# A change to a kernel

A Trainium2 kernel in Tile for eight cores. Each change is traced through the code before it is run; then its result is given, and at the end why.

## The inputs

From the reference program:

~~~python
kernel_name = 'mk_xattn_ffn_d1_seqx_r4_b990bf'
~~~

The reference program's inputs, by name, type and shape, before any split over the cores:

~~~text
x: bfloat16 [4, 512, 512]
ctx_2048: bfloat16 [4, 1024, 512]
L0_xattn_Wq: bfloat16 [512, 512]
L0_xattn_Wg: bfloat16 [512, 512]
L0_xattn_bg: bfloat16 [512]
L0_xattn_Wkv: bfloat16 [1024, 512]
L0_xattn_Wo: bfloat16 [512, 512]
L0_ffn_Wr: bfloat16 [512, 8]
L0_ffn_We: bfloat16 [8, 512, 512]
L0_ffn_be: bfloat16 [8, 512]
~~~

## The kernel

This version passes the check below.

~~~python
import contextlib
from concourse import bass, mybir
from concourse.libnrt import (
    PhysicalAddress,
    get_dma_mask_from_physical,
    logical_to_physical_core_id,
)
BF = mybir.dt.bfloat16
F32 = mybir.dt.float32
AF = mybir.ActivationFunctionType
ALU = mybir.AluOpType
WARM = 16
EPS2_HI = 134.0 * 2.0**-26
def input_shard_spec():
    return {
        "x": (("core_a", "core_b"), "hbm", None),
        "ctx_2048": (("core_a", "core_b"), "hbm", None),
    }
def kernel(tc, ins, outs):
    ET = mybir.EngineType
    with tc.manual_schedule(engines={ET.PE, ET.Activation, ET.DVE, ET.SP, ET.Pool}):
        _body(tc, ins, outs)
def _body(tc, ins, outs):
    nc = tc.nc
    out = outs[0]
    x, ctx = ins["x"], ins["ctx_2048"]
    Wq, Wg, bg = ins["L0_xattn_Wq"], ins["L0_xattn_Wg"], ins["L0_xattn_bg"]
    Wkv, Wo = ins["L0_xattn_Wkv"], ins["L0_xattn_Wo"]
    Wr, We, be = ins["L0_ffn_Wr"], ins["L0_ffn_We"], ins["L0_ffn_be"]
    groups = [list(range(8))]
    with (
        tc.sbuf_pool(name="const", bufs=1) as cp,
        tc.sbuf_pool(name="work", bufs=2) as wp,
        tc.psum_pool(name="ps", bufs=4) as pp,
        contextlib.ExitStack() as es,
    ):
        def mm_tile(shape, name):
            return pp.tile(shape, F32, tag="mm", bufs=4, name=name)
        def tp_tile(shape, name, dt=BF):
            return pp.tile(shape, dt, tag="tp", bufs=2, name=name)
        wkT = cp.tile([128, 4, 512], BF, name="wkT")
        wvT = cp.tile([128, 4, 512], BF, name="wvT")
        wqT = cp.tile([128, 4, 512], BF, name="wqT")
        wgT = cp.tile([128, 4, 512], BF, name="wgT")
        xT = cp.tile([128, 4, 256], BF, name="xT")
        woT = cp.tile([128, 4, 512], BF, name="woT")
        ctxT = cp.tile([128, 4, 512], BF, name="ctxT")
        ctx_sb = cp.tile([128, 4, 512], BF, name="ctx_sb")
        x_sb = cp.tile([128, 2, 512], BF, name="x_sb")
        wo_sb = cp.tile([128, 4, 512], BF, name="wo_sb")
        we_sb = [cp.tile([128, 4, 512], BF, name=f"we_sb{e}") for e in range(8)]
        wr_sb = cp.tile([128, 4, 8], BF, name="wr_sb")
        be_sb = cp.tile([16, 512], BF, name="be_sb")
        bg4 = cp.tile([4, 128], BF, name="bg4")
        def rows(ap):
            return ap.rearrange("(j p) d -> p j d", p=128)
        def load_T(dst, src, r0, r1, d0=0):
            nc.sync.dma_start(out=dst[:, :, d0 : d0 + r1 - r0], in_=src[r0:r1, :], transpose=True)
        ctx_r = rows(ctx[0])
        nc.sync.dma_start(out=ctx_sb[:, 0, :], in_=ctx_r[:, 0, :])
        nc.scalar.dma_start(out=ctx_sb[:, 1, :], in_=ctx_r[:, 1, :])
        load_T(wkT, Wkv, 0, 256)
        load_T(wkT, Wkv, 256, 512, 256)
        load_T(wvT, Wkv, 512, 1024)
        load_T(xT, x[0], 0, 256)
        load_T(wqT, Wq, 0, 512)
        load_T(wgT, Wg, 0, 512)
        load_T(woT, Wo, 0, 512)
        nc.sync.dma_start(out=wo_sb[:], in_=rows(Wo))
        def load_expert(e, after=None):
            ld = nc.sync.dma_start(out=we_sb[e][:], in_=rows(We[e]))
            if after is not None:
                tc.add_manual_dep(
                    ld.ins, after.ins.name,
                    mybir.DependencyInfo(mybir.DependencyClass.Sync, mybir.DependencyReason.DATA),
                    reason="the exchange goes first on the DMA engines")
        ident = cp.tile([128, 128], BF, name="ident")
        ones = cp.tile([128, 128], BF, name="ones")
        mhalf = cp.tile([128, 1], F32, name="mhalf")
        nc.vector.memset(ones[:], 1.0)
        nc.vector.memset(mhalf[:], -0.5)
        nc.gpsimd.affine_select(
            out=ident[:], in_=ones[:], compare_op=ALU.is_equal, fill=0.0, base=0,
            pattern=[[-1, 128]], channel_multiplier=1,
        )
        nc.gpsimd.dma_start(out=ctx_sb[:, 2:4, :], in_=ctx_r[:, 2:4, :])
        bd = cp.tile([128, 4, 128], BF, name="bd")
        ksc = cp.tile([128, 64], BF, name="ksc")
        nc.vector.memset(ksc[:], 0.0)
        nc.vector.memset(bd[:], 0.0)
        eps_p = cp.tile([2, 32], BF, name="eps_p")
        nc.vector.memset(eps_p[:], 2e-6 - EPS2_HI)
        nc.vector.memset(eps_p[0:1, :], EPS2_HI)
        va = [cp.tile([128, 16, 33], BF, name=f"va{s}") for s in range(4)]
        for s in range(4):
            nc.gpsimd.memset(va[s][:, :, 32:33], 1.0)
        nmean_w = cp.tile([128, 128], BF, name="nmean_w")
        nc.vector.memset(nmean_w[:], -1.0 / 512.0)
        mean_w = cp.tile([128, 1], BF, name="mean_w")
        nc.vector.memset(mean_w[:], 1.0 / 512.0)
        wrx = cp.tile([128, 4, 18], BF, name="wrx")
        nc.vector.memset(wrx[:, :, 8:9], 1.0 / 512.0)
        nc.vector.memset(wrx[:, :, 17:18], 0.0)
        nc.gpsimd.memset(be_sb[:], 0.0)
        nc.sync.dma_start(out=be_sb[0:8, :], in_=be[:, :])
        nc.gpsimd.dma_start(out=x_sb[:, 0, :], in_=rows(x[0])[:, 0, :])
        hsel = cp.tile([16, 16, 32], BF, name="hsel")
        nc.gpsimd.tensor_copy(out=hsel[:], in_=ident[0:16, 0:16].unsqueeze(2).to_broadcast([16, 16, 32]))
        sel = cp.tile([16, 8, 128], BF, name="sel")
        nc.gpsimd.tensor_copy(out=sel[:], in_=ident[0:16, 8:16].unsqueeze(2).to_broadcast([16, 8, 128]))
        nc.gpsimd.dma_start(out=x_sb[:, 1, :], in_=rows(x[0])[:, 1, :])
        warm = mm_tile([128, 128], "warm")
        for _ in range(WARM):
            nc.tensor.matmul(warm[:], lhsT=ones[:], rhs=ones[:], start=True, stop=True)
        dve_pid = nc.vector.partition_id()
        def evac(eng, dst, src):
            if eng == "v":
                nc.vector.tensor_copy(out=dst, in_=src)
            else:
                nc.scalar.copy(out=dst, in_=src)
        def transpose_rows(src, dst, eng):
            ps = tp_tile([128, 4, 128], "tp_ps")
            for dt in range(4):
                nc.tensor.transpose(ps[:, dt, :], src[:, dt * 128 : dt * 128 + 128], ident[:])
            evac(eng, dst, ps[:])
        chunks = [(0, 0, 256), (0, 256, 256), (1, 0, 256), (1, 256, 64), (1, 320, 64), (1, 384, 64), (1, 448, 64)]
        sends = [(0, 0, 256), (1, 0, 256), (2, 0, 128), (2, 128, 128)] + [(c, 0, n) for c, (t, f0, n) in enumerate(chunks) if c > 2]
        mark = cp.tile([128, 1], F32, name="mark")
        kva = cp.tile([128, 8, 132], BF, name="kva")
        allr = [cp.tile([128, 8, n], BF, name=f"allr{c}") for c, (t, f0, n) in enumerate(chunks)]
        kvpool = tc.psum_pool(name="kvpool", bufs=1)
        kp_ = kvpool.__enter__()
        kvps = kp_.tile([128, 4, 33], F32, name="kvps")
        def k_mm(s, kp=None, f0=0, n=512):
            kp = kp or mm_tile([128, 512], "kp")
            for dt in range(4):
                nc.tensor.matmul(
                    kp[:, f0 : f0 + n], lhsT=ctxT[:, dt, s * 128 : s * 128 + 128], rhs=wkT[:, dt, f0 : f0 + n],
                    start=dt == 0, stop=dt == 3)
            return kp
        def k_exp(kp):
            ek = wp.tile([128, 512], BF, name="ek")
            nc.scalar.activation(ek[:], kp[:], AF.Exp)
            return ek
        def k_ev(kp):
            return k_phi(kp, k_exp(kp))
        def k_phi(kp, ek):
            rk = wp.tile([128, 512], BF, name="rk")
            nc.vector.tensor_scalar(out=rk[:], in0=ek[:], scalar1=1.0, scalar2=None, op0=ALU.min)
            kf = wp.tile([128, 512], BF, name="kf", bufs=4)
            nc.vector.scalar_tensor_tensor(out=kf[:], in0=kp[:], scalar=0.0, in1=rk[:], op0=ALU.max, op1=ALU.add)
            return kf
        def v_tile(s):
            vp = mm_tile([128, 16, 32], "vp")
            for dt in range(4):
                nc.tensor.matmul(vp[:], lhsT=ctxT[:, dt, s * 128 : s * 128 + 128], rhs=wvT[:, dt, :], start=dt == 0, stop=dt == 3)
            nc.scalar.copy(out=va[s][:, :, 0:32], in_=vp[:])
        def kv_acc(s, kf):
            for g in range(4):
                for j in range(4):
                    h = 4 * g + j
                    nc.tensor.matmul(
                        kvps[32 * j : 32 * j + 32, g, :], lhsT=kf[:, h * 32 : h * 32 + 32], rhs=va[s][:, h, :],
                        start=(s == 0 and g == 0), stop=(s == 3), skip_group_check=True,
                    )
        mv = cp.tile([128, 2, 2], F32, name="mv")
        mr3 = cp.tile([128, 2, 3], BF, name="mr3")
        xcT = cp.tile([128, 4, 256], BF, name="xcT")
        xnT = cp.tile([128, 4, 256], BF, name="xnT")
        sums = cp.tile([128, 2], F32, name="sums")
        nmean = cp.tile([128, 1], F32, name="nmean")
        def mean_parts(t):
            nc.gpsimd.tensor_copy(out=mr3[:, t, 0:1], in_=mv[:, t, 0:1])
            nc.gpsimd.tensor_tensor(out=mr3[:, t, 1:2], in0=mv[:, t, 0:1], in1=mr3[:, t, 0:1], op=ALU.subtract)
        def rstd(t):
            with nc.allow_low_precision("rstd is a matmul operand"):
                nc.gpsimd.tensor_tensor(out=mr3[:, t, 2:3], in0=mv[:, t, 1:2], in1=mhalf[:], op=ALU.pow)
        def stats_dve(t):
            st = wp.tile([128, 6], F32, name="bn_st")
            nc.vector.bn_stats(out=st[:], in_=x_sb[:, t, :])
            nc.vector.bn_aggr(out=mv[:, t, :], in_=st[:])
            mean_parts(t)
            nc.gpsimd.tensor_scalar_add(mv[:, t, 1:2], mv[:, t, 1:2], 1e-5)
            rstd(t)
        def sum_act(t):
            junk = wp.tile([128, 512], BF, name="junk")
            nc.scalar.activation(junk[:], x_sb[:, t, :], AF.Identity, accum_out=sums[:, 0:1])
            nc.gpsimd.tensor_scalar(out=nmean[:], in0=sums[:, 0:1], scalar1=-1.0 / 512.0, scalar2=None, op0=ALU.mult)
            nc.gpsimd.tensor_scalar(out=mv[:, t, 0:1], in0=sums[:, 0:1], scalar1=1.0 / 512.0, scalar2=None, op0=ALU.mult)
            mean_parts(t)
        def var_act(t):
            junk = wp.tile([128, 512], BF, name="junk")
            nc.scalar.activation(junk[:], x_sb[:, t, :], AF.Square, bias=nmean[:], scale=1.0, accum_out=sums[:, 1:2])
            nc.gpsimd.tensor_scalar(
                out=mv[:, t, 1:2], in0=sums[:, 1:2], scalar1=1.0 / 512.0, scalar2=1e-5, op0=ALU.mult, op1=ALU.add)
            rstd(t)
        def spread_stats(t):
            sp = tp_tile([128, 2, 128], "sp", F32)
            for i in range(2):
                nc.tensor.matmul(sp[:, 0, :], lhsT=mr3[:, t, i : i + 1].to_broadcast([128, 128]), rhs=ident[:], start=i == 0, stop=i == 1)
            nc.tensor.matmul(sp[:, 1, :], lhsT=mr3[:, t, 2:3].to_broadcast([128, 128]), rhs=ident[:], start=True, stop=True)
            rb = wp.tile([128, 128], BF, name="rb")
            nc.scalar.copy(out=rb[:], in_=sp[:, 1, :])
            return sp, rb
        def normalize(t, sp_rb):
            sp, rb = sp_rb
            ts = slice(t * 128, t * 128 + 128)
            nc.vector.tensor_tensor(
                out=xcT[:, :, ts], in0=xT[:, :, ts], in1=sp[:, 0, :].unsqueeze(1).to_broadcast([128, 4, 128]), op=ALU.subtract)
            nc.vector.tensor_tensor(
                out=xnT[:, :, ts], in0=xcT[:, :, ts], in1=rb[:].unsqueeze(1).to_broadcast([128, 4, 128]), op=ALU.mult)
        transpose_rows(ctx_sb[:, 0, :], ctxT[:, :, 0:128], "v")
        transpose_rows(ctx_sb[:, 1, :], ctxT[:, :, 128:256], "a")
        kp0 = k_mm(0, None, 0, 256)
        transpose_rows(ctx_sb[:, 2, :], ctxT[:, :, 256:384], "v")
        kp1 = k_mm(1, None, 0, 256)
        transpose_rows(ctx_sb[:, 3, :], ctxT[:, :, 384:512], "a")
        stats_dve(0)
        kp2 = k_mm(2, None, 0, 256)
        k_mm(0, kp0, 256, 256)
        ek0 = k_exp(kp0)
        kf0 = k_phi(kp0, ek0)
        k_mm(1, kp1, 256, 256)
        ek1 = k_exp(kp1)
        kf1 = k_phi(kp1, ek1)
        nc.gpsimd.dma_start(out=wr_sb[:], in_=rows(Wr))
        sum_act(1)
        k_mm(2, kp2, 256, 256)
        ek2 = k_exp(kp2)
        kf2 = k_phi(kp2, ek2)
        var_act(1)
        nc.gpsimd.dma_start(out=bg4[:], in_=bg.rearrange("(g p) -> g p", p=128))
        nc.gpsimd.remote_dma_hostgen_rebase()
        kp3 = k_mm(3)
        ek3 = k_exp(kp3)
        n0 = spread_stats(0)
        normalize(0, n0)
        v_tile(0)
        kf3 = k_phi(kp3, ek3)
        v_tile(1)
        n1 = spread_stats(1)
        normalize(1, n1)
        v_tile(2)
        kv_acc(0, kf0)
        kv_acc(1, kf1)
        cps = tp_tile([128, 8], "cps", F32)
        for dt in range(4):
            nc.tensor.matmul(cps[:], lhsT=nmean_w[:], rhs=wr_sb[:, dt, :], start=dt == 0, stop=dt == 3)
        wrc = wp.tile([128, 4, 8], F32, name="wrc")
        nc.vector.tensor_tensor(
            out=wrc[:], in0=wr_sb[:], in1=cps[:].unsqueeze(1).to_broadcast([128, 4, 8]), op=ALU.add)
        nc.vector.tensor_copy(out=wrx[:, :, 0:8], in_=wrc[:])
        nc.vector.tensor_tensor(out=wrx[:, :, 9:17], in0=wrc[:], in1=wrx[:, :, 0:8], op=ALU.subtract)
        v_tile(3)
        kv_acc(2, kf2)
        bgT = cp.tile([128, 4], F32, name="bgT")
        bps = tp_tile([128, 4], "bps")
        nc.tensor.transpose(bps[:], bg4[:], ident[0:4, 0:4])
        nc.scalar.mul(bgT[:], bps[:], 0.5)
        qf = cp.tile([128, 4, 256], BF, name="qf")
        th = cp.tile([128, 4, 256], BF, name="th")
        def q_mm(g2, ggs, qp=None):
            qp = qp or mm_tile([128, 2, 256], "qp")
            for gg in ggs:
                g = g2 * 2 + gg
                for dt in range(4):
                    nc.tensor.matmul(qp[:, gg, :], lhsT=wqT[:, dt, g * 128 : g * 128 + 128], rhs=xnT[:, dt, :], start=dt == 0, stop=dt == 3)
            return qp
        def q_exp(qp):
            eq = wp.tile([128, 2, 256], BF, name="eq")
            nc.scalar.activation(eq[:], qp[:], AF.Exp)
            return eq
        def q_phi(g2, qp, eq):
            rq = wp.tile([128, 2, 256], BF, name="rq")
            nc.vector.tensor_scalar(out=rq[:], in0=eq[:], scalar1=1.0, scalar2=None, op0=ALU.min)
            nc.vector.scalar_tensor_tensor(out=qf[:, 2 * g2 : 2 * g2 + 2, :], in0=qp[:], scalar=0.0, in1=rq[:], op0=ALU.max, op1=ALU.add)
        def g_mm(g2, ggs, gp=None):
            gp = gp or mm_tile([128, 2, 256], "gp")
            for gg in ggs:
                for dt in range(4):
                    nc.tensor.matmul(
                        gp[:, gg, :], lhsT=wgT[:, dt, (g2 * 2 + gg) * 128 : (g2 * 2 + gg) * 128 + 128], rhs=xnT[:, dt, :],
                        start=dt == 0, stop=dt == 3)
            return gp
        def g_tanh(g, gp):
            nc.scalar.activation(th[:, g, :], gp[:, g % 2, :], AF.Tanh, bias=bgT[:, g : g + 1], scale=0.5)
        woc = cp.tile([128, 4, 512], BF, name="woc")
        def center(g, eng):
            if eng == "a":
                nc.scalar.activation(woc[:, g, :], woT[:, g, :], AF.Identity, bias=ncm[:, g, :], scale=1.0)
            else:
                e = nc.vector if eng == "v" else nc.gpsimd
                e.tensor_scalar(out=woc[:, g, :], in0=woT[:, g, :], scalar1=ws[:, g, 8:9], scalar2=None, op0=ALU.subtract)
        qp0 = q_mm(0, [0, 1])
        eq0 = q_exp(qp0)
        kv_acc(3, kf3)
        kvc = cp.tile([128, 4, 33], BF, name="kvc")
        nc.vector.tensor_copy(out=kvc[:], in_=kvps[:])
        kvpool.__exit__(None, None, None)
        cc = es.enter_context(tc.collective(
            replica_groups=groups, shared_outs=[kva[:]] + [a[:, 1:8, :] for a in allr], sems=1 + len(sends)))
        inc = cc.remote_dma_broadcast_einops(
            kva[:], kvc[:].rearrange("p g e -> p (g e)"), remote_sem=cc.sems[0], repeat="R p f -> S p R f")
        sent = nc.gpsimd.memset(mark[:], 0.0)
        cc.wait_inc(cc.sems[0], inc, acquire=[kva[:]])
        load_expert(0, sent)
        for e in range(1, 8):
            load_expert(e)
        qp1 = q_mm(1, [0, 1])
        eq1 = q_exp(qp1)
        q_phi(0, qp0, eq0)
        gp0 = g_mm(0, [0, 1])
        g_tanh(0, gp0)
        g_tanh(1, gp0)
        q_phi(1, qp1, eq1)
        wms = tp_tile([128, 4, 18], "wms", F32)
        for g in range(4):
            for o in range(4):
                nc.tensor.matmul(
                    wms[:, g, :], lhsT=wo_sb[:, o, g * 128 : g * 128 + 128], rhs=wrx[:, o, :],
                    start=g == 0 and o == 0, stop=o == 3, skip_group_check=True)
        ws = cp.tile([128, 4, 9], F32, name="ws")
        wow = cp.tile([128, 4, 18], BF, name="wow")
        ncm = cp.tile([128, 4, 1], F32, name="ncm")
        nc.vector.tensor_reduce(
            out=ws[:], in_=wms[:].rearrange("p g (k c) -> p g c k", k=2), axis=mybir.AxisListType.X, op=ALU.add)
        nc.gpsimd.tensor_scalar(out=ncm[:], in0=ws[:, :, 8:9], scalar1=-1.0, scalar2=None, op0=ALU.mult)
        nc.gpsimd.tensor_copy(out=wow[:, :, 0:9], in_=ws[:])
        nc.gpsimd.tensor_tensor(out=wow[:, :, 9:18], in0=ws[:], in1=wow[:, :, 0:9], op=ALU.subtract)
        center(0, "p")
        center(1, "a")
        gp1 = g_mm(1, [0, 1])
        g_tanh(2, gp1)
        center(3, "p")
        kvs = cp.tile([128, 4, 33], BF, name="kvs")
        pair = (dve_pid // 2) * 2
        nc.vector.tensor_tensor(
            out=kvs[:].rearrange("p g e -> p (g e)"), in0=kva[:, bass.ds(pair, 1), :].rearrange("p o f -> p (o f)"),
            in1=kva[:, bass.ds(pair + 1, 1), :].rearrange("p o f -> p (o f)"), op=ALU.add)
        for j in range(4):
            p = slice(32 * j, 32 * j + 32)
            nc.vector.tensor_scalar(
                out=ksc[p, j : j + 61 : 20], in0=kvs[p, :, 32:33].rearrange("p g o -> p (g o)"),
                scalar1=2.0, scalar2=None, op0=ALU.mult)
        for j in range(4):
            p = slice(32 * j, 32 * j + 32)
            evac("v", bd[p, :, 32 * j : 32 * j + 32], kvs[p, :, 0:32])
        oppool = tc.psum_pool(name="oppool", bufs=1)
        op_ = oppool.__enter__()
        ops = [op_.tile([128, 512], F32, name=f"op{t}") for t in range(2)]
        agT = cp.tile([128, 4, 256], BF, name="agT")
        def recip_z():
            dn = tp_tile([128, 2, 16], "dn", F32)
            nc.tensor.matmul(
                dn[:].rearrange("p t h -> p (t h)"), lhsT=ones[0:2, :], rhs=eps_p[:], start=True, stop=False, skip_group_check=True)
            for t in range(2):
                for g in range(4):
                    nc.tensor.matmul(
                        dn[:, t, :], lhsT=qf[:, g, t * 128 : t * 128 + 128], rhs=ksc[:, g * 16 : g * 16 + 16],
                        start=False, stop=g == 3, skip_group_check=True)
            zr = wp.tile([128, 2, 16], BF, name="zr")
            with nc.allow_low_precision("z is a matmul operand"):
                nc.vector.reciprocal(out=zr[:], in_=dn[:])
            return zr
        def transpose_z(zr):
            zps = tp_tile([16, 2, 128], "zps")
            for t in range(2):
                nc.tensor.transpose(zps[:, t, :], zr[:, t, :], ident[:])
            zT = wp.tile([16, 256], BF, name="zT")
            nc.scalar.copy(out=zT[:], in_=zps[:].rearrange("h t s -> h (t s)"))
            return zT
        def att_num(h):
            num = mm_tile([128, 2, 256], "num")
            for gg in range(2):
                nc.tensor.matmul(num[:, gg, :], lhsT=bd[:, 2 * h + gg, :], rhs=qf[:, 2 * h + gg, :], start=True, stop=True)
            return num
        def att_gate(h, num):
            tg = wp.tile([128, 2, 256], F32, name="tg")
            nc.vector.scalar_tensor_tensor(
                out=tg[:], in0=th[:, 2 * h : 2 * h + 2, :], scalar=1.0, in1=num[:], op0=ALU.add, op1=ALU.mult)
            return tg
        def att_gate_half(h, num, tg, gg):
            nc.vector.scalar_tensor_tensor(
                out=tg[:, gg, :], in0=th[:, 2 * h + gg, :], scalar=1.0, in1=num[:, gg, :], op0=ALU.add, op1=ALU.mult)
        def att_zb(h, zT):
            zb = mm_tile([128, 2, 256], "zb")
            for gg in range(2):
                g = 2 * h + gg
                nc.tensor.matmul(
                    zb[:, gg, :], lhsT=hsel[:, 4 * g : 4 * g + 4, :].rearrange("k h e -> k (h e)"), rhs=zT[:], start=True, stop=True)
            return zb
        def att_z(h, tg, zb):
            for t in range(2):
                ts = slice(t * 128, t * 128 + 128)
                nc.vector.tensor_tensor(out=agT[:, 2 * h : 2 * h + 2, ts], in0=tg[:, :, ts], in1=zb[:, :, ts], op=ALU.mult)
        x2ps = [op[:].rearrange("p (o s) -> p o s", s=128) for op in ops]
        x2Ts, lgs, rss, lgps, sqs = {}, {}, {}, {}, {}
        def lg_x(t):
            if t == 0:
                lg2 = tp_tile([128, 2, 18], "lg", F32)
                lgps[0], lgps[1] = lg2[:, 0, :], lg2[:, 1, :]
            for dt in range(4):
                nc.tensor.matmul(
                    lgps[t], lhsT=xT[:, dt, t * 128 : t * 128 + 128], rhs=wrx[:, dt, :],
                    start=t == 0 and dt == 0, stop=False, skip_group_check=True)
        def lg_a(t):
            for g in range(4):
                nc.tensor.matmul(
                    lgps[t], lhsT=agT[:, g, t * 128 : t * 128 + 128], rhs=wow[:, g, :],
                    start=False, stop=g == 3, skip_group_check=True)
        def x_part(t):
            nc.tensor.matmul(
                x2ps[t], lhsT=ident[:], rhs=xcT[:, :, t * 128 : t * 128 + 128], start=True, stop=False, skip_group_check=True)
        def o_proj(t, h):
            for o in range(4):
                for g in (2 * h, 2 * h + 1):
                    nc.tensor.matmul(
                        x2ps[t][:, o, :], lhsT=woc[:, g, o * 128 : o * 128 + 128], rhs=agT[:, g, t * 128 : t * 128 + 128],
                        start=False, stop=g == 3, skip_group_check=True)
        def x2_evac(t):
            x2T = wp.tile([128, 4, 128], BF, name="x2T")
            nc.scalar.copy(out=x2T[:], in_=x2ps[t])
            x2Ts[t] = x2T
        def square(t):
            sq = wp.tile([128, 4, 128], BF, name="sq")
            nc.vector.tensor_tensor(out=sq[:], in0=x2Ts[t][:], in1=x2Ts[t][:], op=ALU.mult)
            sqs[t] = sq
        def var(t):
            vps = tp_tile([128, 1], "vps", F32)
            for o in range(4):
                nc.tensor.matmul(vps[:], lhsT=sqs[t][:, o, :], rhs=mean_w[:], start=o == 0, stop=o == 3)
            ve = wp.tile([128, 1], F32, name="bn_ve")
            nc.vector.tensor_scalar_add(ve[:], vps[:], 1e-5)
            rs = wp.tile([128, 1], F32, name="bn_rs")
            nc.gpsimd.tensor_tensor(out=rs[:], in0=ve[:], in1=mhalf[:], op=ALU.pow)
            rss[t] = rs
        def residual(t):
            for o in range(4):
                nc.tensor.matmul(
                    ops[t][:, o * 128 : o * 128 + 128], lhsT=x2Ts[t][:, o, :], rhs=ident[:],
                    start=o == 0, stop=False, skip_group_check=True)
        zr = recip_z()
        x_part(0)
        num0 = att_num(0)
        tg0 = att_gate(0, num0)
        g_tanh(3, gp1)
        zT = transpose_z(zr)
        num1 = att_num(1)
        lg_x(0)
        lg_x(1)
        zb0 = att_zb(0, zT)
        tg1 = wp.tile([128, 2, 256], F32, name="tg")
        att_gate_half(1, num1, tg1, 0)
        att_z(0, tg0, zb0)
        zb1 = att_zb(1, zT)
        x_part(1)
        att_gate_half(1, num1, tg1, 1)
        att_z(1, tg1, zb1)
        center(2, "a")
        o_proj(0, 0)
        o_proj(1, 0)
        gts, gbs = {}, {}
        def router(t):
            lg = wp.tile([128, 9], F32, name="lgs")
            nc.vector.tensor_reduce(
                out=lg[:], in_=lgps[t].rearrange("p (k c) -> p c k", k=2), axis=mybir.AxisListType.X, op=ALU.add)
            lgs[t] = lg
            lg = lgs[t][:, 0:8]
            m8 = wp.tile([128, 8], F32, name="m8")
            nc.vector.max(out=m8[:], in_=lg)
            lc = wp.tile([128, 8], F32, name="lc")
            nc.vector.tensor_scalar(out=lc[:], in0=lg, scalar1=m8[:, 0:1], scalar2=None, op0=ALU.subtract)
            yield
            nc.vector.memset(m8[:, 2:8], 3.0e38)
            mr = wp.tile([128, 8], F32, name="mr")
            nc.vector.match_replace(out=mr[:], in_to_replace=m8[:], in_values=lg, imm_value=-3.0e38)
            yield
            rs = rss[t]
            ex = wp.tile([128, 8], F32, name="ex")
            nc.scalar.activation(ex[:], lc[:], AF.Exp, scale=rs[:])
            yield
            ge = wp.tile([128, 8], F32, name="ge")
            sm = wp.tile([128, 1], F32, name="sm")
            nc.vector.scalar_tensor_tensor(out=ge[:], in0=mr[:], scalar=-2.9e38, in1=ex[:], op0=ALU.is_lt, op1=ALU.mult, accum_out=sm[:])
            rsm = wp.tile([128, 1], F32, name="rsm")
            nc.vector.reciprocal(out=rsm[:], in_=sm[:])
            g16 = wp.tile([128, 16], BF, name="g16")
            gt = wp.tile([128, 8], F32, name="gt")
            nc.vector.tensor_scalar(out=g16[:, 0:8], in0=ge[:], scalar1=rsm[:], scalar2=None, op0=ALU.mult)
            nc.vector.tensor_scalar(out=g16[:, 8:16], in0=ge[:], scalar1=rsm[:], scalar2=rs[:], op0=ALU.mult, op1=ALU.mult)
            if t == 0:
                nc.vector.tensor_scalar(out=gt[:], in0=ge[:], scalar1=rsm[:], scalar2=rs[:], op0=ALU.mult, op1=ALU.mult)
            gts[t], gbs[t] = gt, g16
            yield
        def gates_tr():
            gtp = tp_tile([16, 2, 128], "gtp")
            for t in range(2):
                nc.tensor.transpose(gtp[:, t, :], gbs[t][:], ident[:])
            gT = wp.tile([16, 2, 128], BF, name="gT")
            nc.scalar.copy(out=gT[:], in_=gtp[:])
            for t in range(2):
                gTs[t] = gT[:, t, :]
        def bias_acc(t):
            nc.tensor.matmul(ops[t][:], lhsT=gTs[t], rhs=be_sb[:], start=False, stop=False, skip_group_check=True)
        g_dram = nc.dram_tensor([8, 128], BF)
        gTs, gbcs, gxs = {}, [cp.tile([128, 8, 128], BF, name=f"gbc{t}") for t in range(2)], {}
        def spread(t, e0, e1):
            gp = tp_tile([128, 4, 128], "gbp", F32)
            for e in range(e0, e1):
                nc.tensor.matmul(gp[:, e - e0, :], lhsT=sel[:, e, :], rhs=gTs[t], start=True, stop=True)
            nc.scalar.copy(out=gbcs[t][:, e0:e1, :], in_=gp[:, 0 : e1 - e0, :])
        def scale_in(t, e):
            gx = wp.tile([128, 4, 128], BF, name="gx", bufs=12)
            nc.vector.tensor_tensor(
                out=gx[:], in0=x2Ts[t][:], in1=gbcs[t][:, e, :].unsqueeze(1).to_broadcast([128, 4, 128]), op=ALU.mult)
            gxs[t, e] = gx
        def acc_mm(t, e, f0=0, n=512):
            for dt in range(4):
                nc.tensor.matmul(
                    ops[t][:, f0 : f0 + n], lhsT=gxs[t, e][:, dt, :], rhs=we_sb[e][:, dt, f0 : f0 + n],
                    start=False, stop=(e == 7 and dt == 3), skip_group_check=True)
        res = [a[:, 0, :] for a in allr]
        chain = []
        def exp_mm(e, between=None, at=3):
            ep = mm_tile([128, 512], "ep")
            for dt in range(4):
                if dt == at and between is not None:
                    between()
                nc.tensor.matmul(ep[:], lhsT=x2Ts[0][:, dt, :], rhs=we_sb[e][:, dt, :], start=dt == 0, stop=dt == 3)
            return ep
        def exp_evac(e, ep):
            acc = wp.tile([128, 512], F32, name="acc", bufs=3)
            nc.vector.scalar_tensor_tensor(
                out=acc[:], in0=ep[:], scalar=gts[0][:, e : e + 1], in1=chain[-1][:], op0=ALU.mult, op1=ALU.add)
            chain.append(acc)
        o_proj(0, 1)
        x2_evac(0)
        o_proj(1, 1)
        x2_evac(1)
        lg_a(0)
        lg_a(1)
        r0, r1 = router(0), router(1)
        square(0)
        next(r0)
        next(r0)
        ep0 = exp_mm(0, lambda: var(0))
        square(1)
        next(r1)
        next(r1)
        next(r0)
        residual(0)
        ep1 = exp_mm(1, lambda: var(1), at=1)
        next(r0)
        residual(1)
        next(r1)
        ep2 = exp_mm(2)
        next(r1)
        ep3 = exp_mm(3, gates_tr, at=2)
        nc.sync.dma_start(out=g_dram[:, :], in_=gTs[1][8:16, :])
        nc.sync.dma_start(out=gbcs[1][:], in_=g_dram[:, :].unsqueeze(0).to_broadcast([128, 8, 128]))
        acc = wp.tile([128, 512], F32, name="acc", bufs=3)
        nc.scalar.activation(acc[:], ep0[:], AF.Copy, scale=gts[0][:, 0:1])
        chain.append(acc)
        spread(0, 5, 8)
        bias_acc(0)
        bias_acc(1)
        exp_evac(1, ep1)
        for e in range(5, 8):
            scale_in(0, e)
        exp_evac(2, ep2)
        ep4 = exp_mm(4)
        acc1 = wp.tile([128, 384], F32, name="acc1")
        nc.scalar.activation(acc1[:], ops[1][:, 128:512], AF.Identity, bias=lgs[1][:, 8:9], scale=1.0)
        acc_mm(0, 5)
        exp_evac(3, ep3)
        acc_mm(0, 6)
        exp_evac(4, ep4)
        acc_mm(0, 7)
        for e in range(4):
            scale_in(1, e)
        for c in range(2):
            f = slice(256 * c, 256 * c + 256)
            nc.vector.scalar_tensor_tensor(
                out=res[c], in0=ops[0][:, f], scalar=lgs[0][:, 8:9], in1=chain[-1][:, f], op0=ALU.add, op1=ALU.add)
        for e in range(4, 8):
            scale_in(1, e)
        epb = mm_tile([128, 128], "epb")
        def last_mm(ep, e, f0, n):
            for dt in range(4):
                nc.tensor.matmul(
                    ep[:], lhsT=gxs[1, e][:, dt, :], rhs=we_sb[e][:, dt, f0 : f0 + n],
                    start=(e == 0 and dt == 0), stop=(e == 7 and dt == 3))
        for e in range(4):
            acc_mm(1, e, 0, 128)
            last_mm(epb, e, 128, 128)
        for e in range(4, 8):
            acc_mm(1, e, 0, 128)
        nc.vector.tensor_scalar(out=res[2][:, 0:128], in0=ops[1][:, 0:128], scalar1=lgs[1][:, 8:9], scalar2=None, op0=ALU.add)
        for e in range(4, 8):
            last_mm(epb, e, 128, 128)
        nc.vector.tensor_tensor(out=res[2][:, 128:256], in0=epb[:], in1=acc1[:, 0:128], op=ALU.add)
        for c in range(3, len(chunks)):
            _, f0, n = chunks[c]
            ep = mm_tile([128, n], "epl")
            for e in range(8):
                last_mm(ep, e, f0, n)
            nc.vector.tensor_tensor(out=res[c], in0=ep[:], in1=acc1[:, f0 - 128 : f0 - 128 + n], op=ALU.add)
        for arm in tc.SwitchCoreId([mybir.EngineType.Pool], n=512):
            rank = arm.logical % 8
            root = logical_to_physical_core_id(arm.logical - rank, arm.node_id_4, trn_type="TRN2")
            pa = PhysicalAddress.from_phys(root, node_id=arm.node_id_4)
            if rank:
                mask = get_dma_mask_from_physical(arm.pa.phys, root)
                for i, (c, f0, n) in enumerate(sends):
                    cc.remote_dma(allr[c][:, rank, f0 : f0 + n], res[c][:, f0 : f0 + n], remote_sem=cc.sems[1 + i],
                                  pid=pa.pnc, routing_id=pa.rid, dma_engine_mask=mask)
            else:
                cc.wait_entry_barrier(synchronizes=[a[:, 1:8, :] for a in allr])
                masks = [
                    get_dma_mask_from_physical(
                        logical_to_physical_core_id(arm.logical + r, arm.node_id_4, trn_type="TRN2"), root)
                    for r in range(1, 8)
                ]
                tot = sum(bin(m).count("1") for m in masks)
                for i, (c, f0, n) in enumerate(sends):
                    cc.wait_inc(cc.sems[1 + i], tot, acquire=[allr[c][:, 1:8, f0 : f0 + n]])
        es.close()
        o_r = out.rearrange("b (h t p) f -> p (b h) t f", h=2, t=2, p=128)
        pid = nc.partition_id()
        with tc.If(pid == 0):
            for c, (t, f0, n) in enumerate(chunks):
                nc.sync.dma_start(out=o_r[:, :, t, f0 : f0 + n], in_=allr[c][:])
        oppool.__exit__(None, None, None)
~~~

## The check

Each version is built for the chip and then run in the instruction-level simulator with its race detector on. The run must end, and the outputs must be finite and agree with the reference within bounds. A version can fail by a data race, a semaphore race, a deadlock, NaN or inf, wrong values, a read of memory that it has not written, or a refusal by the build. The simulator fills memory that was never written with NaN and refuses most reads of bytes that still belong to an earlier tile. Tile gives a tile its slot at its first write; tiles of one tag take their slots in the order in which the code first writes them, while other ready work may be reordered; a deadlock over slots is found when the kernel is built.

## Change 1, to the kernel above

~~~diff
--- before.py
+++ after.py
@@ -104,8 +104,6 @@
         nc.gpsimd.memset(be_sb[:], 0.0)
         nc.sync.dma_start(out=be_sb[0:8, :], in_=be[:, :])
         nc.gpsimd.dma_start(out=x_sb[:, 0, :], in_=rows(x[0])[:, 0, :])
-        hsel = cp.tile([16, 16, 32], BF, name="hsel")
-        nc.gpsimd.tensor_copy(out=hsel[:], in_=ident[0:16, 0:16].unsqueeze(2).to_broadcast([16, 16, 32]))
         sel = cp.tile([16, 8, 128], BF, name="sel")
         nc.gpsimd.tensor_copy(out=sel[:], in_=ident[0:16, 8:16].unsqueeze(2).to_broadcast([16, 8, 128]))
         nc.gpsimd.dma_start(out=x_sb[:, 1, :], in_=rows(x[0])[:, 1, :])
@@ -331,7 +329,6 @@
         center(1, "a")
         gp1 = g_mm(1, [0, 1])
         g_tanh(2, gp1)
-        center(3, "p")
         kvs = cp.tile([128, 4, 33], BF, name="kvs")
         pair = (dve_pid // 2) * 2
         nc.vector.tensor_tensor(
@@ -362,13 +359,6 @@
             with nc.allow_low_precision("z is a matmul operand"):
                 nc.vector.reciprocal(out=zr[:], in_=dn[:])
             return zr
-        def transpose_z(zr):
-            zps = tp_tile([16, 2, 128], "zps")
-            for t in range(2):
-                nc.tensor.transpose(zps[:, t, :], zr[:, t, :], ident[:])
-            zT = wp.tile([16, 256], BF, name="zT")
-            nc.scalar.copy(out=zT[:], in_=zps[:].rearrange("h t s -> h (t s)"))
-            return zT
         def att_num(h):
             num = mm_tile([128, 2, 256], "num")
             for gg in range(2):
@@ -379,15 +369,14 @@
             nc.vector.scalar_tensor_tensor(
                 out=tg[:], in0=th[:, 2 * h : 2 * h + 2, :], scalar=1.0, in1=num[:], op0=ALU.add, op1=ALU.mult)
             return tg
-        def att_gate_half(h, num, tg, gg):
-            nc.vector.scalar_tensor_tensor(
-                out=tg[:, gg, :], in0=th[:, 2 * h + gg, :], scalar=1.0, in1=num[:, gg, :], op0=ALU.add, op1=ALU.mult)
-        def att_zb(h, zT):
+        def att_zb(h, zr):
             zb = mm_tile([128, 2, 256], "zb")
-            for gg in range(2):
-                g = 2 * h + gg
-                nc.tensor.matmul(
-                    zb[:, gg, :], lhsT=hsel[:, 4 * g : 4 * g + 4, :].rearrange("k h e -> k (h e)"), rhs=zT[:], start=True, stop=True)
+            for t in range(2):
+                for gg in range(2):
+                    g = 2 * h + gg
+                    nc.tensor.matmul(
+                        zb[:, gg, t * 128 : t * 128 + 128],
+                        lhsT=zr[:, t, 4 * g : 4 * g + 4].unsqueeze(2).to_broadcast([128, 4, 32]), rhs=ident[:], start=True, stop=True)
             return zb
         def att_z(h, tg, zb):
             for t in range(2):
@@ -440,25 +429,23 @@
                     ops[t][:, o * 128 : o * 128 + 128], lhsT=x2Ts[t][:, o, :], rhs=ident[:],
                     start=o == 0, stop=False, skip_group_check=True)
         zr = recip_z()
-        x_part(0)
         num0 = att_num(0)
         tg0 = att_gate(0, num0)
+        num1 = att_num(1)
         g_tanh(3, gp1)
-        zT = transpose_z(zr)
-        num1 = att_num(1)
+        zb0 = att_zb(0, zr)
+        att_z(0, tg0, zb0)
+        zb1 = att_zb(1, zr)
+        x_part(0)
+        x_part(1)
+        tg1 = att_gate(1, num1)
+        att_z(1, tg1, zb1)
+        center(2, "a")
+        center(3, "a")
+        o_proj(0, 0)
+        o_proj(1, 0)
         lg_x(0)
         lg_x(1)
-        zb0 = att_zb(0, zT)
-        tg1 = wp.tile([128, 2, 256], F32, name="tg")
-        att_gate_half(1, num1, tg1, 0)
-        att_z(0, tg0, zb0)
-        zb1 = att_zb(1, zT)
-        x_part(1)
-        att_gate_half(1, num1, tg1, 1)
-        att_z(1, tg1, zb1)
-        center(2, "a")
-        o_proj(0, 0)
-        o_proj(1, 0)
         gts, gbs = {}, {}
         def router(t):
             lg = wp.tile([128, 9], F32, name="lgs")
~~~

### Trace

1. The diff, hunk by hunk.
 - Hunk 1 removes `hsel` (const pool, [16, 16, 32] BF) and its Pool copy from `ident`.
 - Hunk 2 removes `center(3, "p")`, a Pool write of `woc[:, 3, :]`.
 - Hunk 3 removes `transpose_z`: one "tp" PSUM tile, `zT` in the work pool, two PE transposes, one ACT copy.
 - Hunk 4 removes `att_gate_half`. `att_zb` now takes `zr` and issues four matmuls per "mm" tile, with `zr[:, t, 4 * g : 4 * g + 4].unsqueeze(2).to_broadcast([128, 4, 32])` as stationary and `ident[:]` as moving operand.
 - Hunk 5 reorders the calls: `num1` earlier, both `x_part` calls after `zb1`, a whole `att_gate(1, num1)`, `center(3, "a")` on ACT, and `lg_x` after the first `o_proj` pair.

2. Is any removed name still used? `hsel` was read only in the old `att_zb`, `zT` only as its argument, and `att_gate_half` and `transpose_z` only in the replaced call block. Both new calls, `att_zb(0, zr)` and `att_zb(1, zr)`, match the new signature. `tg1` comes from `att_gate`, which makes its own `wp.tile(..., name="tg")`. No name is left dangling.

3. What does the new `att_zb` compute? A matmul gives lhsT.T @ rhs, so `out[m, n] = sum_k lhsT[k, m] * ident[k, n] = lhsT[n, m]`. For t=0, h=0, gg=0, column m of the stationary operand is `zr[:, 0, m // 32]`, since 4 heads are each repeated 32 times. Hence `zb[m, 0, n] = z[token n, head m // 32]`. For t=1, h=1, gg=1: g=3, heads 12 to 15, output columns `zb[:, 1, 128:256]`.
 The old form selected `zT[4g + m // 32, token]` through `hsel`, where `zT` was `zr` transposed. Both carry the same bf16 value times 1.0 plus zeros. The feature layout also matches `bd`, whose blocks are `32 * j`. Values agree.

4. Are the operands legal? The stationary has 128 partitions and 4*32 = 128 columns, within the 128×128 array. The moving operand is [128, 128] BF and the output [128, 128] F32. Dim 0 of `zr[:, t, ...]` steps one row and the later steps are 1 and 0, inside the row, as the Trainium skill's SBUF page requires of an operand's partitions.
 Would the builder accept an unflattened [128, 4, 32] stationary against a two-dimensional output slice? The (4, 32) pair cannot be merged into one step, so three dimensions must go through. `spread_stats` hands over a zero-step stationary, but in two dimensions. For operand ranks that need not match, `v_tile` writes `vp[:]` of [128, 16, 32] from a flat `wvT[:, dt, :]`; that concerns output and moving operand only. The ISA form has room for several step/count pairs. No printed line refuses it, and none shows this exact form; a small doubt remains.
 `zr` is BF and `ident` is BF, so the dtypes match.

5. Four matmuls with `start=True` in one bank: can one destroy another's output? `zb` is 2*256*4 = 2048 bytes, one bank. The Trainium skill's PSUM page says `first_mm` clears the written-bits of the whole bank over the quadrants and leaves the data. Trips: (t=0, gg=0) writes columns 0..127, (0,1) 256..383, (1,0) 128..255, (1,1) 384..511. Each is a complete one-matmul group on disjoint columns, and nothing accumulates afterwards. All 512 columns are written before `att_z` reads them, so no NaN comes from here.

6. Who writes `zr` and `ident` before PE reads them? `nc.vector.reciprocal(out=zr[:], in_=dn[:])` writes all of `zr`, and `ident` comes from `affine_select`. Both are tile accesses that Tile tracks, so PE is ordered after DVE's write of `zr` and Pool's write of `ident`. `zr` has one allocation in a tag of two slots and stays live until `zb1`.

7. "mm" slots, four of them, in first-write order around the change: qp0, qp1, gp0, gp1, num0, num1, zb0, zb1, ep0.
 - num0 needs qp0 freed by `q_phi(0, ...)`, already emitted on DVE.
 - num1 needs qp1 freed by `q_phi(1, ...)`, emitted earlier.
 - zb0 needs gp0 freed by tanh 0 and 1.
 - zb1 needs gp1 freed by tanh 2 and 3, or num0 freed by `att_gate(0, num0)`. `g_tanh(3, gp1)` stands before both `att_zb` calls and needs only gp1 and `bgT`.
 - ep0 to ep3 take slots freed by then: num0 and num1 are read by the two gates, zb0 and zb1 by `att_z`. All of these stand earlier in the code.

 No cycle appears.

8. "tp" slots, two of them: wms, dn, then lg2 (zps gone), vps0, vps1, gtp. lg2 takes the slot of wms, freed by the `tensor_reduce` into `ws`. vps0 takes that of dn, freed by the reciprocal. lg2 stays until both routers have reduced it; meanwhile vps0 needs only the other slot. vps1 can take vps0's after `ve` reads it. Losing one tile from the sequence causes no wait on a later reader.

9. Do the four engine queues wait on each other under this order?
 - PE: dn, num0, num1, zb0, zb1, x_part(0), x_part(1), o_proj, lg_x.
 - DVE: reciprocal, gate 0, `att_z` 0, gate 1, `att_z` 1.
 - ACT: tanh 3, center 2, center 3, then `x2_evac(0)`.
 - Pool: `center(0, "p")`, later the `pow` of `var`.

 `att_z(0)` waits for zb0, which waits for the reciprocal. `o_proj(0, 0)` waits for `agT` and for `woc` 0 and 1. Every edge points back in program order.

10. Does the whole `att_gate(1, num1)` read finished data? It reads `th[:, 2:4, :]`: g=2 from `g_tanh(2, gp1)`, g=3 from `g_tanh(3, gp1)`, both earlier in the code. One operand is in PSUM and one in SBUF, which keeps VectorE within its single PSUM tensor input.

11. `center(3, "a")`: `activation(woc[:, 3, :], woT[:, 3, :], AF.Identity, bias=ncm[:, 3, :])`. `ncm` holds all four groups, from `ncm[:]` = -1 times `ws[:, :, 8:9]`; the bias is a [128, 1] F32 operand. woT + (-mean) equals the Pool subtraction. Its first reader is `o_proj(0, 1)` with g in (2, 3), issued later, and Tile orders it.

12. PSUM accumulation after the reorder. `x_part(t)` has `start=True` and covers all 512 columns of `ops[t]`; both stand before `o_proj(0, 0)` and `o_proj(1, 0)`, whose matmuls have `start=False` and add. PE matmuls complete in program order, as the Trainium skill's tensor-engine page states. `lg_x(0)` with dt=0 clears the bits of lg2; `lg_x(1)` then overwrites its own 18 columns with bits clear; `lg_a` comes after both. The sums stay right.
 The `ops` bank that `kvps` may have held is free after `kvc` copied it, far earlier.

13. Pool neighbours: the `sel` copy now follows the memset of `be_sb` and a DMA issue, and reads `ident` partitions 0..15. Tile orders it after `affine_select`. The collective's sends, waits and semaphores are untouched. SBUF use shrinks.

14. Weighing: every order, slot and value closes. The riskiest new access is the three-dimensional zero-step stationary read of `zr`. Its bytes are closed by `nc.vector.reciprocal(out=zr[:], in_=dn[:])`, its arithmetic by step 3; only builder acceptance of its shape is not shown by a line. The forecast is a pass, with a build refusal as the main alternative.

Verdict before the run: it passes the check (chance of passing: 91 in 100).

### Result

The version was refused by the build.

~~~text
AssertionError: matmul: the stationary operand (lhsT) lowers to [[32, 128], [1, 4], [0, 32]], which must be a [K, M] pattern with exactly one free dimension (got 3 dims including the partition dim); slice or rearrange lhsT so its free dims merge (the compiler back end: "RHS AP can only have one free dimension")
~~~

## Trying a fix

The message refuses a stationary operand with more than one free dimension. In `att_zb`, `zr[:, t, 4 * g : 4 * g + 4].unsqueeze(2).to_broadcast([128, 4, 32])` gives all three pairs: [32, 128] is the row of 2*16 elements over 128 partitions, [1, 4] the heads, [0, 32] the repeat. Steps 1 and 0 cannot merge. Step 4 saw this shape but left only a doubt. The change set it off by dropping `hsel`, whose stored repeats did merge. A repair must store the repeated reciprocals contiguously, so that four heads times 32 become 128 columns of step 1. `recip_z` is the place: one copy there serves all eight matmuls and keeps `transpose_z` gone. The stationary in `spread_stats` has one free dimension, so it needs no mending.

~~~diff
--- before.py
+++ after.py
@@ -359,5 +359,8 @@
             with nc.allow_low_precision("z is a matmul operand"):
                 nc.vector.reciprocal(out=zr[:], in_=dn[:])
-            return zr
+            zw = cp.tile([128, 32, 32], BF, name="zw")
+            nc.vector.tensor_copy(
+                out=zw[:], in_=zr[:].rearrange("p t h -> p (t h)").unsqueeze(2).to_broadcast([128, 32, 32]))
+            return zw
         def att_num(h):
             num = mm_tile([128, 2, 256], "num")
@@ -377,5 +380,6 @@
                     nc.tensor.matmul(
                         zb[:, gg, t * 128 : t * 128 + 128],
-                        lhsT=zr[:, t, 4 * g : 4 * g + 4].unsqueeze(2).to_broadcast([128, 4, 32]), rhs=ident[:], start=True, stop=True)
+                        lhsT=zr[:, 16 * t + 4 * g : 16 * t + 4 * g + 4, :].rearrange("k h e -> k (h e)"),
+                        rhs=ident[:], start=True, stop=True)
             return zb
         def att_z(h, tg, zb):
~~~

Each stationary slice is now four adjacent rows of 32 in `zw`, one run of 128 elements, as with the old `hsel` slice. Index 16t + 4g ends at 32 for t=1, g=3, so it stays inside. `zw` takes 2048 bytes per partition, the same as the removed `hsel` plus two slots of `zT`. The added DVE copy follows the reciprocal and precedes gate 0, closing no wait cycle. The main risk is a second fault in the reordered calls that the refusal hid. Chance of passing: 90 in 100.

The patched version passed the check.

The pass confirms that a stored, flattened stationary operand is accepted and that the reordered calls hold; the patched version was not run on a chip. The patch cures the fault for the check. It gives up reading the repeats straight from `zr`: `zw` and one more DVE copy, ahead of `att_gate(0, num0)`, are added. The copy could also stand on Pool, as that of `hsel` did; no run tested that. Storing the repeats is one repair, not the only one as the text before the patch has it: a matmul per head with `zr[:, t, h : h + 1].to_broadcast([128, 32])` as stationary and an output of 32 partitions, as `kv_acc` writes, would also have one free dimension.

## Why change 1 failed

The rule that decides the case comes from the build's own message: a stationary operand has one partition dimension and exactly one free dimension. Before the change, `hsel` held its repeats as written elements, and the old `att_zb` flattened them with `.rearrange("k h e -> k (h e)")`.

On a chip. The build refuses this version, so no program exists and nothing reaches a chip.

The trace in hindsight. Step 4 held the fault and let it go. It stated that "The (4, 32) pair cannot be merged into one step, so three dimensions must go through", then ended with "No printed line refuses it" and "a small doubt remains". That closes a legality question on the absence of a rule. The evidence it used, `vp[:]` against `wvT[:, dt, :]`, concerns the output and the moving operand, as the step itself says.

The printed code gave a warning. The removed `att_zb` flattened its stationary explicitly, and the zero-step stationaries in `spread_stats`, such as `mr3[:, t, 2:3].to_broadcast([128, 128])`, have one free dimension. Multi-dimensional matmul operands appear only as `rhs`, such as `xcT[:, :, t * 128 : t * 128 + 128]`, or as the output, such as `vp[:]`; outside the new `att_zb` none is an `lhsT`.

Step 14 repeated the doubt and named a build refusal as the main alternative, yet ranked it far below a pass. The arithmetic of steps 3 and 5 holds: the patched version keeps the same map.

To carry over. When a change gives a matmul's `lhsT` a new access pattern, by a broadcast or by a slice over several dimensions, write out its step/count pairs and check that the free dimensions merge into one. A multi-dimensional `rhs` or output elsewhere is no evidence for the stationary operand.
